# Second layernorm: semaphore counts once the Newton step for rstd2 runs on the Pool engine

A Trainium2 kernel in raw Bass, reviewed for correctness before it was run.

## The reference

~~~python
import numpy as np
import jax
import jax.numpy as jnp
def _softmax(x, axis=-1):
    return jax.nn.softmax(x, axis=axis)
def _gelu(x):
    return jax.nn.gelu(x, approximate=True)
def _silu(x):
    return jax.nn.silu(x)
def _sigmoid(x):
    return jax.nn.sigmoid(x)
def _layernorm(x, axis=-1, eps=1e-05):
    m = jnp.mean(x, axis=axis, keepdims=True)
    v = jnp.var(x, axis=axis, keepdims=True)
    return (x - m) / jnp.sqrt(v + eps)
def _scatter_add(tgt, idx, src, axis=0):
    return tgt.at[idx].add(src)
def _segment_sum(src, seg, n):
    return jax.ops.segment_sum(src, seg, n)
kernel_name = 'mk_xattn_ffn_d1_seqx_r8_7d802f'
def setup_inputs(seed: int=0):
    np.random.seed(seed)
    _w = jnp.asarray
    def _rec_inputs():
        import jax
        import jax.numpy as jnp
        _rk = jax.random.key(seed)
        x = 7.22e-05 + 1 * jax.random.normal(jax.random.fold_in(_rk, 1), (8, 56, 128), jnp.float32)
        _lenS = 56 - jax.random.randint(jax.random.fold_in(_rk, 7), (8,), 0, max(1, 56 // 4) + 1, jnp.int32)
        _lenS2 = 1500 - jax.random.randint(jax.random.fold_in(_rk, 8), (8,), 0, max(1, 1500 // 4) + 1, jnp.int32)
        _ctx_768P = jax.random.normal(jax.random.fold_in(_rk, 11), (8, 16, 96), jnp.float32)
        _ctx_768c = jax.random.dirichlet(jax.random.fold_in(_rk, 511), 0.3 * jnp.ones((16,), jnp.float32), (8, 1500))
        _ctx_768t = jnp.einsum('bsk,bkd->bsd', _ctx_768c, _ctx_768P)
        _ctx_768t = _ctx_768t * jax.lax.rsqrt(jnp.mean(jnp.square(_ctx_768t)) + 1e-12) * 0.953939
        ctx_768 = 2.09791e-05 + 1.00001 * (_ctx_768t + 0.3 * jax.random.normal(jax.random.fold_in(_rk, 611), (8, 1500, 96), jnp.float32))
        return (x, ctx_768)
    x, ctx_768 = _rec_inputs()
    def _L0_xattn_setup():
        import jax, jax.numpy as jnp
        import numpy as np
        HEADS = 8
        DIM_HEAD = 64
        SCALE = DIM_HEAD ** (-0.5)
        key = jax.random.key(seed)
        ks = jax.random.split(key, 7)
        b, n, m = (4, 256, 128)
        qd, cd, inner = (128, 96, HEADS * DIM_HEAD)
        s = lambda fan_in: 1.0 / np.sqrt(fan_in)
        return {'x': jax.random.normal(ks[0], (b, n, qd), jnp.float32), 'context': jax.random.normal(ks[1], (b, m, cd), jnp.float32), 'Wq': jax.random.normal(ks[2], (qd, inner), jnp.float32) * s(qd), 'Wk': jax.random.normal(ks[3], (cd, inner), jnp.float32) * s(cd), 'Wv': jax.random.normal(ks[4], (cd, inner), jnp.float32) * s(cd), 'Wout': jax.random.normal(ks[5], (inner, qd), jnp.float32) * s(inner), 'bout': jax.random.normal(ks[6], (qd,), jnp.float32) * 0.01}
    _L0_xattn_all = _L0_xattn_setup()
    _L0_xattn_in = {k: v for k, v in _L0_xattn_all.items() if k in ('Wq', 'Wk', 'Wv', 'Wout', 'bout')}
    del _L0_xattn_all
    def _L0_ffn_setup():
        import jax, jax.numpy as jnp
        import numpy as np
        QMAX = 127.0
        def _ste_round(v):
            return v + jax.lax.stop_gradient(jnp.round(v) - v)
        def _act_fake_quant(x, clip_factor):
            scale = jax.nn.sigmoid(clip_factor) * jnp.max(jnp.abs(x)) / QMAX
            return jnp.clip(_ste_round(x / scale), -QMAX - 1.0, QMAX) * scale
        def _weight_fake_quant(w):
            scale = jnp.max(jnp.abs(w), axis=1, keepdims=True) / QMAX
            return jnp.clip(_ste_round(w / scale), -QMAX - 1.0, QMAX) * scale
        key = jax.random.key(seed)
        k1, k2, k3, k4 = jax.random.split(key, 4)
        B, S, H, I = (8, 1024, 128, 352)
        return {'x': jax.random.normal(k1, (B, S, H), dtype=jnp.float32), 'clip_x': jnp.full((1,), 4.0, dtype=jnp.float32), 'clip_down': jnp.full((1,), 4.0, dtype=jnp.float32), 'w_gate': jax.random.normal(k2, (I, H), dtype=jnp.float32) * 0.02, 'w_up': jax.random.normal(k3, (I, H), dtype=jnp.float32) * 0.02, 'w_down': jax.random.normal(k4, (H, I), dtype=jnp.float32) * 0.02}
    _L0_ffn_all = _L0_ffn_setup()
    _L0_ffn_in = {k: v for k, v in _L0_ffn_all.items() if k in ('clip_x', 'clip_down', 'w_gate', 'w_up', 'w_down')}
    del _L0_ffn_all
    return {'x': x, 'ctx_768': ctx_768, 'L0_xattn_Wq': _L0_xattn_in['Wq'], 'L0_xattn_Wk': _L0_xattn_in['Wk'], 'L0_xattn_Wv': _L0_xattn_in['Wv'], 'L0_xattn_Wout': _L0_xattn_in['Wout'], 'L0_xattn_bout': _L0_xattn_in['bout'], 'L0_ffn_clip_x': _L0_ffn_in['clip_x'], 'L0_ffn_clip_down': _L0_ffn_in['clip_down'], 'L0_ffn_w_gate': _L0_ffn_in['w_gate'], 'L0_ffn_w_up': _L0_ffn_in['w_up'], 'L0_ffn_w_down': _L0_ffn_in['w_down']}
def reference(x, ctx_768, L0_xattn_Wq, L0_xattn_Wk, L0_xattn_Wv, L0_xattn_Wout, L0_xattn_bout, L0_ffn_clip_x, L0_ffn_clip_down, L0_ffn_w_gate, L0_ffn_w_up, L0_ffn_w_down):
    import jax
    import jax.numpy as jnp
    def _L0_xattn_ref(x, context, Wq, Wk, Wv, Wout, bout):
        import jax, jax.numpy as jnp
        import numpy as np
        HEADS = 8
        DIM_HEAD = 64
        SCALE = DIM_HEAD ** (-0.5)
        b, n, _ = x.shape
        m = context.shape[1]
        q = (x @ Wq).reshape(b, n, HEADS, DIM_HEAD)
        k = (context @ Wk).reshape(b, m, HEADS, DIM_HEAD)
        v = (context @ Wv).reshape(b, m, HEADS, DIM_HEAD)
        sim = jnp.einsum('bihd,bjhd->bhij', q, k) * SCALE
        attn = jax.nn.softmax(sim, axis=-1)
        out = jnp.einsum('bhij,bjhd->bihd', attn, v).reshape(b, n, HEADS * DIM_HEAD)
        return out @ Wout + bout
    def _L0_ffn_ref(x, clip_x, clip_down, w_gate, w_up, w_down):
        import jax, jax.numpy as jnp
        import numpy as np
        QMAX = 127.0
        def _ste_round(v):
            return v + jax.lax.stop_gradient(jnp.round(v) - v)
        def _act_fake_quant(x, clip_factor):
            scale = jax.nn.sigmoid(clip_factor) * jnp.max(jnp.abs(x)) / QMAX
            return jnp.clip(_ste_round(x / scale), -QMAX - 1.0, QMAX) * scale
        def _weight_fake_quant(w):
            scale = jnp.max(jnp.abs(w), axis=1, keepdims=True) / QMAX
            return jnp.clip(_ste_round(w / scale), -QMAX - 1.0, QMAX) * scale
        xq = _act_fake_quant(x, clip_x[0])
        gate = jnp.einsum('bsh,ih->bsi', xq, _weight_fake_quant(w_gate))
        up = jnp.einsum('bsh,ih->bsi', xq, _weight_fake_quant(w_up))
        h = _act_fake_quant(jax.nn.silu(gate) * up, clip_down[0])
        return jnp.einsum('bsi,hi->bsh', h, _weight_fake_quant(w_down))
    x = x + _L0_xattn_ref(_layernorm(x, axis=-1), ctx_768, L0_xattn_Wq, L0_xattn_Wk, L0_xattn_Wv, L0_xattn_Wout, L0_xattn_bout)
    x = x + _L0_ffn_ref(_layernorm(x, axis=-1), L0_ffn_clip_x, L0_ffn_clip_down, L0_ffn_w_gate, L0_ffn_w_up, L0_ffn_w_down)
    return x
_drawn_inputs = setup_inputs
def setup_inputs(seed=0):
    import zlib
    import numpy as np
    out = dict(_drawn_inputs(seed))
    spreads = {}
    factors = {'L0_xattn_bout': 5.997,
     'L0_ffn_w_gate': 5.712,
     'L0_ffn_w_up': 5.062,
     'L0_ffn_w_down': 5.111}
    for name, (base, spread) in spreads.items():
        noise = np.random.default_rng([zlib.crc32(name.encode()), seed]).standard_normal(out[name].shape)
        drawn = base * np.exp(spread * noise) if base else spread * noise
        out[name] = jnp.asarray(drawn.astype(out[name].dtype))
    for name, factor in factors.items():
        out[name] = (out[name] * factor).astype(out[name].dtype)
    return out
~~~

## The kernel before

This version deadlocked:

~~~text
DeadlockException: Deadlock detected!
simulate(): machine quiescent with 29 timeline(s) still parked — deadlock:
  core 0 I-137: parked on SemWait { wait: SyncWait { sync_type: semaphore, id: 148, ant_name: Some("max_made"), wait_mode: sem_ge_imm, wait_value: Some(21), wait_reg: None }, receive_overhead_ns: 0 }
  core 0 I-1457: parked on SemWait { wait: SyncWait { sync_type: semaphore, id: 160, ant_name: Some("ln2_step"), wait_mode: sem_ge_imm, wait_value: Some(5), wait_reg: None }, receive_overhead_ns: 7 }
  core 0 I-1458: parked on DeviceAcquire { device: Engine { engine: DVE, component: WAIT_STAGE }, role: OTHER, parts: DeviceParts { mask: 65535, mode: 0 } }
  core 0 I-1460: parked on DeviceAcquire { device: Engine { engine: DVE, component: WAIT_STAGE }, role: OTHER, parts: DeviceParts { mask: 65535, mode: 0 } }
  core 0 I-1462: parked on DeviceAcquire { device: Engine { engine: DVE, component: WAIT_STAGE }, role: OTHER, parts: DeviceParts { mask: 65535, mode: 0 } }
  core 0 I-1464: parked on DeviceAcquire { device: Engine { engine: DVE, component: WAIT_STAGE }, role: OTHER, parts: DeviceParts { mask: 65535, mode: 0 } }
  core 0 I-1466: parked on DeviceAcquire { device: Engine { engine: DVE, component: WAIT_STAGE }, role: OTHER, parts: DeviceParts { mask: 65535, mode: 0 } }
  core 0 I-1468: parked on DeviceAcquire { device: Engine { engine: DVE, component: WAIT_STAGE }, role: OTHER, parts: DeviceParts { mask: 65535, mode: 0 } }
[cut]
~~~

Parts that the change does not touch are left out, as marked.

~~~python
import concourse.bass as bass
from concourse import mybir
from contextlib import ExitStack
F32 = mybir.dt.float32
F32R = mybir.dt.float32r
BF16 = mybir.dt.bfloat16
I8 = mybir.dt.int8
ACT = mybir.ActivationFunctionType
ALU = mybir.AluOpType
AX = mybir.AxisListType
B, S, D = 8, 56, 128
M, C = 1500, 96
H, DH = 8, 64
F = 352
KT = 125
T = M // KT
HQ = H * S
G = 4
GQ = HQ // G
MC = 500
NM = M // MC
CHUNKS = G * NM
PAIRS = B // 2
TOK = 2 * S
ALLTOK = B * S
LAG = 3
LO_POOL = tuple(range(0, T, 2))
LO_DVE = tuple(range(1, T, 2))
HALF_T = T // 2
THIRD_T = T // 3
FIRST_CHUNK_PLAN = (0, 1, 1, 1, 1, 1, 1, 2, 2, 2)
FULL_HEADS = 3
HP = H // 2
RING = 4
SCALE = DH ** -0.5
EPS = 1e-5
QMAX = 127.0
HALVES = [slice(0, ALLTOK // 2), slice(ALLTOK // 2, ALLTOK)]
FT = [(0, 128), (128, 128), (256, 96)]
# ... lines 40 to 49 left out
def program(nc, x_d, ctxT_d, ctx_d, wqT_d, wkT_d, wvT_d, wout_d, misc_d, wg_d, wu_d, wd_d, out_d):
    stack = ExitStack()
    with stack:
        def sb(name, shape, dt=F32):
            return stack.enter_context(nc.sbuf_tensor(name, shape, dt))
        def ps(name, cols=512, dt=F32):
            return stack.enter_context(nc.psum_tensor(name, [128, cols], dt))
        def sem(name):
            return stack.enter_context(nc.semaphore(name))
# ... lines 59 to 80 left out
        stats2, mv2 = sb("stats2", [TOK, 6]), sb("mv2", [TOK, 2])
        veps2, rstd2, nt2 = sb("veps2", [TOK, 1]), sb("rstd2", [TOK, 1]), sb("nt2", [TOK, 1])
        q_hi = sb("q_hi", [C + 1, B, HQ], F32R)
        q_lo = sb("q_lo", [C, B, HQ], F32R)
# ... lines 85 to 142 left out
        names = """
# ... lines 144 to 147 left out
            max_scored chunk_max_made max_made scored exp_made lo_made lo_dve_made pv_done norm_step attn_made last_attn_made
            projected x1_made x1_kept ln2_step veps2_made pow2_made x_centred xh_made
            w_step w_quantised sig_spread wT_made wT_copied
            xhT_made x1T_made x1T_copied xmax3_step xmax_step xmax_spread xscale_made x8_made x_quantised
# ... lines 152 to 230 left out
        def _(pool):
# ... lines 232 to 292 left out
            for n in range(T * B):
# ... lines 294 to 324 left out
                if b % 2 and b >= 3 and t == 2:
                    p = (b - 3) // 2
                    pool.wait_ge(s.veps2_made, p + 1)
                    pool.tensor_tensor(rstd2[:, :], veps2[:, :], minus_half[:, 0:1], ALU.pow)\
                        .then_inc(s.pow2_made, 1)
                    pool.wait_ge(s.pow2_made, 4 * p + 1)
                    pool.tensor_tensor(nt2[:, :], rstd2[:, :], rstd2[:, :], ALU.mult).then_inc(s.pow2_made, 1)
                    pool.wait_ge(s.pow2_made, 4 * p + 2)
                    pool.tensor_scalar(nt2[:, :], nt2[:, :], veps2[:, :], 3.0, ALU.mult, ALU.subtract)\
                        .then_inc(s.pow2_made, 1)
                    pool.wait_ge(s.pow2_made, 4 * p + 3)
                    pool.tensor_tensor(rstd2[:, :], nt2[:, :], rstd2[:, :], ALU.mult).then_inc(s.pow2_made, 1)
                    pool.wait_ge(s.pow2_made, 4 * p + 4)
            pool.wait_ge(s.veps2_made, PAIRS)
            pool.tensor_tensor(rstd2[:, :], veps2[:, :], minus_half[:, 0:1], ALU.pow).then_inc(s.pow2_made, 1)
            pool.wait_ge(s.silu_made, 3)
            pool.wait_ge(s.up2_made, 1)
# ... lines 342 to 437 left out
                        act.wait_ge(s.wvo_copied, 2)
                    act.activation(p_x[0:KT, 0:HQ], p_s[n % 2][0:KT, 0:HQ], ACT.Exp, scale=SCALE)\
                        .then_inc(s.exp_made, 1)
                if n == 0:
                    split_q(5)
                if b == 0 and t < 2:
                    ctxT1_hi(t + 1)
                if t in (3, 6) and b + 1 < B:
                    split_ctx_hi(b + 1, t // 3 - 1)
                if t in (5, 8, 11) and b + 2 < B:
                    split_ctxT_hi(b + 2, t // 3 - 1)
            act.wait_ge(s.clip_step, 2)
            for k in range(2):
                act.activation(ident_sig[k][:, :], ident[:, :], ACT.Copy, scale=sig127[:, k:k + 1])\
                    .then_inc(s.sig_spread, 1)
            for k, dst in enumerate((wgT[:, :], wuT[:, :], wdT[:, :, :])):
                src = p_mb[k].bitcast(BF16)
                act.wait_ge(s.wT_made, k + 1)
                if k < 2:
                    act.activation(dst, src[:, 0:F], ACT.Copy).then_inc(s.wT_copied, 1)
                else:
                    act.activation(dst[:, 0:2, :], src[:, 0:2 * D].rearrange("p (f n) -> p f n", n=D), ACT.Copy)
                    act.activation(dst[0:96, 2, :], src[0:96, 2 * D:3 * D], ACT.Copy).then_inc(s.wT_copied, 1)
            act.activation(warm[:, :], sig127[0:1, :], ACT.Silu)
            act.wait_ge(s.x1T_made, 1)
            act.activation(x1T[:, :], p_s[0][:, 0:ALLTOK], ACT.Copy).then_inc(s.x1T_copied, 1)
            act.wait_ge(s.xmax_step, 6)
            others = HALVES[1]
            act.activation(x8[:, others], xh_banks[1][:, others], ACT.Copy, scale=xs[:, 2:3]).then_inc(s.x8_made, 1)
            act.wait_ge(s.xscale_made, 1)
            for k, cols in enumerate(HALVES):
                act.wait_ge(s.gate_made, k + 1)
                act.activation(silu[:, 0, cols], g0_banks[k][:, cols], ACT.Silu, scale=xscale[:, 0:1])\
                    .then_inc(s.silu_made, 1)
            act.wait_ge(s.gate_made, 3)
            act.activation(silu[0:96, 2, :], g_banks[2][0:96, 0:ALLTOK], ACT.Silu, scale=xscale[0:96, 2:3])\
                .then_inc(s.silu_made, 1)
            act.wait_ge(s.up_made, 2)
            act.activation(up2[:, HALVES[1]], u2_banks[1][0:96, HALVES[1]], ACT.Identity, scale=xscale[0:96, 5:6])\
                .then_inc(s.up2_made, 1)
            act.wait_ge(s.gate_made, 4)
            act.activation(silu[:, 1, :], g_banks[1][:, 0:ALLTOK], ACT.Silu, scale=xscale[:, 1:2]).then_inc(s.silu_made, 1)
            act.wait_ge(s.h_made, 4)
            act.wait_ge(s.hs_made, 1)
            act.activation(h8[:, 1, :], hh[:, 1, 0:ALLTOK], ACT.Copy, scale=hs[:, 2:3]).then_inc(s.h8_made, 1)
            act.wait_ge(s.h8_made, 1)
            act.activation(hq[:, 1, :], h8[:, 1, :], ACT.Copy).then_inc(s.h1_quantised, 1)
            act.wait_ge(s.y_step, 3)
            act.dma_start(out_d[:, HALVES[1]], y[:, HALVES[1]]).then_inc(s.out_stored, 16)
        @block.vector
        def _(dve):
            dve.memset(filler[:, :], 0.0).then_inc(s.filler_made, 1)
            dve.memset(warm[:, :], 0.0).then_inc(s.warm_made, 1)
            dve.memset(hh[:, 1, ALLTOK:ALLTOK + 2], 0.0)
            dve.memset(wmax[:, :], 1.0).then_inc(s.w_step, 1)
            dve.wait_ge(s.x0_loaded, 16)
            dve.bn_stats(stats[:, 0, :], x_in[:, 0, :]).then_inc(s.ln0_step, 1)
            dve.wait_ge(s.ln0_step, 1)
            dve.bn_aggr(mv[:, 0, :], stats[:, 0, :]).then_inc(s.ln0_step, 1)
            dve.wait_ge(s.ln0_step, 2)
            dve.tensor_scalar(veps[:, 0:1], mv[:, 0, 1:2], EPS, None, ALU.add).then_inc(s.ln0_step, 1)
            dve.wait_ge(s.ln0_step, 3)
            dve.wait_ge(s.pow_made, 1)
            dve.scalar_tensor_tensor(nt[:, 0:1], rstd[:, 0:1], rstd[:, 0:1], veps[:, 0:1], ALU.mult, ALU.mult)\
                .then_inc(s.ln0_step, 1)
            dve.wait_ge(s.ln0_step, 4)
            dve.scalar_tensor_tensor(rstd[:, 0:1], nt[:, 0:1], 3.0, rstd[:, 0:1], ALU.subtract, ALU.mult)\
                .then_inc(s.ln0_step, 1)
            dve.wait_ge(s.ln0_step, 5)
            dve.tensor_scalar(xn[:, 0, :], x_in[:, 0, :], mv[:, 0, 0:1], rstd[:, 0:1],
                              ALU.subtract, ALU.mult).then_inc(s.xn0_made, 1)
            dve.wait_ge(s.x_loaded, 16)
            for p in range(1, PAIRS):
                last = dve.bn_stats(stats[:, p, :], x_in[:, p, :])
            last.then_inc(s.ln_step, 1)
            dve.wait_ge(s.ln_step, 1)
            for p in range(1, PAIRS):
                last = dve.bn_aggr(mv[:, p, :], stats[:, p, :])
            last.then_inc(s.ln_step, 1)
            dve.wait_ge(s.ln_step, 2)
            dve.tensor_scalar(veps[:, 1:PAIRS], mv[:, 1:PAIRS, 1], EPS, None, ALU.add).then_inc(s.ln_step, 1)
            dve.wait_ge(first_ctxT_loaded[0], 16)
            dve.tensor_copy(ctxT_hi[0][0:C, key_piece(0)], ctxT_in[0][:, key_piece(0)]).then_inc(s.ctxT0_hi_made, 1)
            dve.wait_ge(first_ctxT_loaded[1], 16)
            dve.tensor_copy(ctxT_hi[0][0:C, key_piece(1)], ctxT_in[0][:, key_piece(1)]).then_inc(s.ctxT0_rest_made, 1)
            def first_chunk(k):
                dve.wait_ge(s.max_scored, k + 1)
                dve.reduce_max(chunk_max[:, 0, k:k + 1], p_mb[k][0:GQ, 0:MC], AX.X).then_inc(s.first_chunk_made, 1)
            dve.wait_ge(s.ln_step, 3)
            dve.wait_ge(s.pow_made, 2)
            newton(dve, rstd[:, 1:PAIRS], nt[:, 1:PAIRS], veps[:, 1:PAIRS], s.ln_step, 3)
            dve.scalar_tensor_tensor(nt[:, 1:PAIRS], mv[:, 1:PAIRS, 0], -1.0, rstd[:, 1:PAIRS], ALU.mult, ALU.mult)\
                .then_inc(s.shift_made, 1)
            for k in range(NM):
                first_chunk(k)
            dve.wait_ge(s.first_chunk_made, NM)
            dve.reduce_max(maxima[0][:, 0:1], chunk_max[:, 0, :], AX.X).then_inc(s.first_max_made, 1)
            def first_max(g):
                dve.wait_ge(s.max_scored, NM * (g + 1))
                banks = (p_m, p_n)[g % 2][0:GQ, :].rearrange("p (k c) -> p k c", k=NM)
                dve.reduce_max(maxima[0][:, g:g + 1], banks[:, :, 0:MC], AX.XY).then_inc(s.first_max_made, 1)
            def split_q_lo(h):
                dve.wait_ge(s.q_hi_made, h + 1)
                heads_q = slice(h * S, (h + 1) * S)
                dve.tensor_tensor(q_lo[:, 1:B, heads_q],
                                  q_banks[h][0:C, S:ALLTOK].rearrange("p (b i) -> p b i", i=S),
                                  q_hi[0:C, 1:B, heads_q], ALU.subtract).then_inc(s.last_q_lo_made, 1)
            def chunk(b, c):
                dve.wait_ge(s.max_scored, CHUNKS * b + c + 1)
                dve.reduce_max(chunk_max[:, c // NM, c % NM:c % NM + 1], p_mb[c % NM][0:GQ, 0:MC], AX.X)\
                    .then_inc(s.chunk_max_made, 1)
            def group(b, g):
                dve.wait_ge(s.chunk_max_made, CHUNKS * (b - 1) + NM * g + NM)
                dve.reduce_max(maxima[b % 2][:, g:g + 1], chunk_max[:, g, :], AX.X).then_inc(s.max_made, 1)
            for g in range(1, G):
                first_max(g)
            def e_lo_from_psum(n):
                k = n % RING
                dve.wait_ge(s.exp_made, 2 * n + 2)
                dve.tensor_tensor(e_lo[:, k, :], p_x[0:KT, 0:HQ], e_hi[:, k, :], ALU.subtract).then_inc(s.lo_dve_made, 1)
            def normalise(b, par, step):
                done = 5 * b
                if step == 0:
                    dve.wait_ge(s.pv_done, T * b + T)
                    dve.transpose(den_t[:, :], p_o[par][C:128, 0:HQ]).then_inc(s.norm_step, 1)
                elif step == 1:
                    dve.wait_ge(s.norm_step, done + 1)
                    for r in range(0, C, 32):
                        dve.reciprocal(inv_t[r:r + 32, :], den_t[:, :].rearrange("p (k j) -> p k j", j=32)[:, :, 0])\
                            .then_inc(s.norm_step, 1)
                elif step == 2:
                    dve.wait_ge(s.norm_step, done + 4)
                    dve.transpose(inv[:, :], inv_t[:, :].unsqueeze(2).to_broadcast([C, HQ // 32, 32]))\
                        .then_inc(s.norm_step, 1)
                else:
                    dve.wait_ge(s.norm_step, done + 5)
                    dve.tensor_tensor(attn[:, :, par, :], p_o[par][0:C, 0:HQ].rearrange("p (h i) -> p h i", i=S),
                                      inv[:, :].rearrange("p (h i) -> p h i", i=S), ALU.mult)\
                        .then_inc(s.attn_made, 1)
            def normalise_last():
                step = norm_half
                n_blocks = HQ // 64
                halves = [(k, slice(k * (HQ // 2), (k + 1) * (HQ // 2)), slice(k * n_blocks, (k + 1) * n_blocks),
                           slice(k * (H // 2), (k + 1) * (H // 2))) for k in range(2)]
                def columns(k, cols, blocks, heads):
                    dve.transpose(den_t[:, cols], p_o[1][C:128, cols]).then_inc(step[k], 1)
                def invert():
                    for k in range(2):
                        dve.wait_ge(step[k], 1)
                    for r in range(0, C, 32):
                        dve.reciprocal(inv_t[r:r + 32, :], den_t[:, :].rearrange("p (k j) -> p k j", j=32)[:, :, 0])\
                            .then_inc(step[0], 1)
                def rows(k, cols, blocks, heads):
                    dve.wait_ge(step[0], 4)
                    dve.transpose(inv[:, cols], inv_t[:, blocks].unsqueeze(2).to_broadcast([C, n_blocks, 32]))\
                        .then_inc(step[k], 1)
                def scale(k, cols, blocks, heads):
                    dve.wait_ge(step[k], 5 - 3 * k)
                    dve.tensor_tensor(attn[:, heads, 1, :], p_o[1][0:C, cols].rearrange("p (h i) -> p h i", i=S),
                                      inv[:, cols].rearrange("p (h i) -> p h i", i=S), ALU.mult)\
                        .then_inc(s.last_attn_made, 1)
                dve.wait_ge(s.pv_done, T * B)
                columns(*halves[0])
                columns(*halves[1])
                invert()
                for half in halves:
                    rows(*half)
                    scale(*half)
            def residual(p, step):
                if step == 0:
                    dve.wait_ge(s.projected, p + 1)
                    if p == 0:
                        dve.wait_ge(s.xb_made, 1)
                    dve.tensor_tensor(x1_now[:, :], p_o[1][0:TOK, 0:D],
                                      xb[:, p, :], ALU.add)\
                        .then_inc(s.x1_made, 1)
                elif step == 1:
                    dve.wait_ge(s.x1_made, p + 1)
                    dve.bn_stats(stats2[:, :], x1_now[:, :]).then_inc(s.ln2_step, 1)
                elif step == 2:
                    dve.wait_ge(s.ln2_step, 4 * p + 1)
                    dve.tensor_scalar(x1[:, p, :], x1_now[:, :], 1.0, None, ALU.mult).then_inc(s.x1_kept, 1)
                    dve.bn_aggr(mv2[:, :], stats2[:, :]).then_inc(s.ln2_step, 1)
                else:
                    dve.wait_ge(s.ln2_step, 4 * p + 2)
                    dve.tensor_scalar(veps2[:, :], mv2[:, 1:2], EPS, None, ALU.add).then_inc(s.veps2_made, 1)
            def layernorm2(p):
                dve.tensor_scalar(x1_now[:, :], x1_now[:, :], mv2[:, 0:1], None, ALU.subtract)\
                    .then_inc(s.x_centred, 1)
                dve.wait_ge(s.pow2_made, 4 * p + 4)
                dve.wait_ge(s.x_centred, p + 1)
                dve.tensor_scalar(xh[:, p, :], x1_now[:, :], rstd2[:, :], -0.5, ALU.mult, ALU.mult).then_inc(s.xh_made, 1)
            jobs = [(w[0:fn, f, :], q[0:fn, f, :], winv[0:fn, k + f:k + f + 1], slice((k + f) * D, (k + f + 1) * D))
                    for k, w, q in ((0, wg, wg_q), (3, wu, wu_q)) for f, (_, fn) in enumerate(FT)]
            jobs += [(wd[:, :], wd_q[:, :], winv[:, 6:7], slice(6 * D, 6 * D + F))]
            def quantise_weights(step):
                if step == 0:
                    dve.wait_ge(s.ffn_loaded, 80)
                    for k, w in ((0, wg), (3, wu)):
                        dve.reduce_max(wmax[:, k:k + 2], w[:, 0:2, :], AX.X, apply_absolute_value=True)
                        dve.reduce_max(wmax[0:96, k + 2:k + 3], w[0:96, 2, :], AX.X, apply_absolute_value=True)
                    dve.reduce_max(wmax[:, 6:7], wd[:, :], AX.X, apply_absolute_value=True).then_inc(s.w_step, 1)
                elif step == 1:
                    dve.wait_ge(s.w_step, 2)
                    dve.tensor_scalar(wscale[:, :], wmax[:, :], 1.0 / QMAX, None, ALU.mult).then_inc(s.w_step, 1)
                    dve.wait_ge(s.w_step, 3)
                    dve.reciprocal(winv[:, :], wscale[:, :]).then_inc(s.w_step, 1)
                elif step < 4:
                    dve.wait_ge(s.w_step, 4)
                    for w, q, r, cols in (jobs[0:3], jobs[3:])[step - 2]:
                        dve.tensor_scalar(w8[0:w.shape[0], cols], w, r, None, ALU.mult).then_inc(s.w_step, 1)
                else:
                    for n in (range(4), range(4, 7))[step - 4]:
                        w, q, r, cols = jobs[n]
                        dve.wait_ge(s.w_step, 5 + n)
                        dve.tensor_copy(q, w8[0:w.shape[0], cols]).then_inc(s.w_quantised, 1)
            for b in range(B):
                if b == 0:
                    split_q_lo(3)
                    split_q_lo(4)
                for t in range(T):
                    n = T * b + t
                    at = chunks_at(b, t)
                    for nb, c in at:
                        chunk(nb, c)
                        if c % NM == NM - 1:
                            group(nb, c // NM)
                    if b == 0 and t == 1:
                        split_q_lo(5)
                    if b == 0 and t in (2, 3):
                        split_q_lo(t + 4)
                    if n and (n - 1) % T in LO_DVE:
                        e_lo_from_psum(n - 1)
                    if b == 1 and t == 8:
                        dve.wait_ge(s.clip_exp, 1)
                        dve.tensor_scalar(sig127[:, :], sig127[:, :], 1.0, QMAX, ALU.add, ALU.mult)\
                            .then_inc(s.clip_step, 1)
                    if b == 1 and t == 9:
                        dve.wait_ge(s.clip_step, 1)
                        dve.reciprocal(sig127[:, :], sig127[:, :]).then_inc(s.clip_step, 1)
                    if 3 <= t <= 6 and b:
                        normalise(b - 1, (b - 1) % 2, t - 3)
                    if b % 2 == 0 and b and t >= T - 3:
                        for step in ((0,), (1,), (2, 3))[t - (T - 3)]:
                            residual((b - 2) // 2, step)
                    if b % 2 and b >= 3 and t == 9:
                        layernorm2((b - 3) // 2)
                    if b == B - 1 and t % 2:
                        quantise_weights(t // 2)
            e_lo_from_psum(T * B - 1)
            dve.reduce_max(xmax[:, 0:3], xh[:, 0:3, :], AX.X, apply_absolute_value=True).then_inc(s.xmax3_step, 1)
            dve.wait_ge(s.xmax3_step, 1)
            dve.reduce_max(xmax[:, 2:3], xmax[:, 0:3], AX.X).then_inc(s.xmax_step, 1)
            normalise_last()
            dve.wait_ge(s.projected, PAIRS)
            dve.bn_stats(stats2[:, :], p_x[0:TOK, 0:D]).then_inc(s.ln2_step, 1)
            dve.wait_ge(s.ln2_step, 4 * PAIRS - 3)
            dve.bn_aggr(mv2[:, :], stats2[:, :]).then_inc(s.ln2_step, 1)
            dve.wait_ge(s.ln2_step, 4 * PAIRS - 2)
            dve.tensor_scalar(veps2[:, :], mv2[:, 1:2], EPS, None, ALU.add).then_inc(s.veps2_made, 1)
            dve.tensor_scalar(x1_now[:, :], p_x[0:TOK, 0:D], mv2[:, 0:1], None, ALU.subtract).then_inc(s.xmax_step, 1)
            dve.wait_ge(s.xmax_step, 2)
            dve.reduce_max(xmax1[:, :], x1_now[:, :], AX.X, apply_absolute_value=True).then_inc(s.xmax_step, 1)
            dve.wait_ge(s.pow2_made, PAIRS)
            newton_one(dve, rstd2[:, :], nt2[:, :], veps2[:, :], s.ln2_step, 4 * (PAIRS - 1) + 2)
            dve.tensor_scalar(xmax[:, 3:4], xmax1[:, :], rstd2[:, :], -0.5, ALU.mult, ALU.mult).then_inc(s.xmax_step, 1)
            dve.tensor_scalar(xh[:, PAIRS - 1, :], x1_now[:, :], rstd2[:, :], -0.5, ALU.mult, ALU.mult)\
                .then_inc(s.xh_made, 1)
            dve.tensor_copy(x1[:, PAIRS - 1, :], p_x[0:TOK, 0:D]).then_inc(s.x1_kept, 1)
            dve.wait_ge(s.xmax_spread, 1)
            dve.reduce_max(xs[:, 1:2], p_mb[0][:, 0:2 * TOK], AX.X).then_inc(s.xmax_step, 1)
            dve.wait_ge(s.xmax_step, 5)
            dve.reciprocal(xs[:, 2:3], xs[:, 1:2]).then_inc(s.xmax_step, 1)
            dve.tensor_scalar(xscale[:, :], wscale[:, 0:6], xs[:, 1:2], None, ALU.mult).then_inc(s.xscale_made, 1)
            own, others = HALVES
            dve.wait_ge(s.xmax_step, 6)
            dve.wait_ge(s.xhT_made, 1)
            dve.tensor_scalar(x8[:, own], xh_banks[0][:, own], xs[:, 2:3], None, ALU.mult).then_inc(s.xmax_step, 1)
            dve.wait_ge(s.xmax_step, 7)
            dve.tensor_copy(xq[:, own], x8[:, own]).then_inc(s.x_quantised, 1)
            dve.wait_ge(s.x8_made, 1)
            dve.tensor_copy(xq[:, others], x8[:, others]).then_inc(s.x_quantised, 1)
            def multiply(f, cols, n_silu, n_up):
                fn = FT[f][1]
                dve.wait_ge(s.up_made, n_up)
                dve.wait_ge(s.silu_made, n_silu)
                dve.scalar_tensor_tensor(hh[0:fn, f, cols], u_banks[f][0:fn, cols], xscale[0:fn, 3 + f:4 + f],
                                         silu[0:fn, f, cols], ALU.mult, ALU.mult).then_inc(s.h_made, 1)
            def largest(k, f):
                fn = FT[f][1]
                dve.reduce_max(hh[0:fn, 1, ALLTOK + k:ALLTOK + k + 1], hh[0:fn, f, 0:ALLTOK], AX.X,
                               apply_absolute_value=True).then_inc(s.h_step, 1)
            multiply(0, own, 1, 1)
            multiply(0, others, 2, 1)
            multiply(2, own, 3, 2)
            dve.wait_ge(s.h_made, 2)
            largest(0, 0)
            multiply(1, slice(0, ALLTOK), 4, 3)
            dve.wait_ge(s.h_made, 3)
            dve.wait_ge(s.last_h_made, 1)
            largest(1, 2)
            dve.wait_ge(s.h_made, 4)
            dve.wait_ge(s.h_step, 2)
            dve.reduce_max(hmax1[:, :], hh[:, 1, :], AX.X, apply_absolute_value=True).then_inc(s.hmax_ready, 1)
            dve.wait_ge(s.hmax_spread, 1)
            dve.reduce_max(hs[:, 1:2], p_o[0][:, 0:128], AX.X).then_inc(s.h_step, 1)
            dve.wait_ge(s.h_step, 3)
            dve.reciprocal(hs[:, 2:3], hs[:, 1:2]).then_inc(s.hs_made, 1)
            dve.wait_ge(s.hs_made, 1)
            for f in (0, 2):
                fn = FT[f][1]
                dve.tensor_scalar(h8[0:fn, f, :], hh[0:fn, f, 0:ALLTOK], hs[0:fn, 2:3], None, ALU.mult).then_inc(s.h_step, 1)
            for k, f in enumerate((0, 2)):
                fn = FT[f][1]
                dve.wait_ge(s.h_step, 4 + k)
                dve.tensor_copy(hq[0:fn, f, :], h8[0:fn, f, :]).then_inc(s.h_quantised, 1)
            dve.tensor_tensor(hs[:, 0:1], hs[:, 1:2], wscale[:, 6:7], ALU.mult).then_inc(s.y_step, 1)
            dve.wait_ge(s.y_step, 1)
            for k, cols in enumerate(HALVES):
                dve.wait_ge(s.y_made, k + 1)
                dve.scalar_tensor_tensor(y[:, cols], y_banks[k][:, 0:ALLTOK // 2], hs[:, 0:1], x1T[:, cols],
                                         ALU.mult, ALU.add).then_inc(s.y_step, 1)
        @block.tensor
        def _(pe):
            def busy(n, bank):
                for _ in range(n):
                    pe.matmul(bank[:, :], filler[:, :].to_broadcast([128, 128]),
                              filler[:, :].to_broadcast([128, 512]), start=True, stop=True)
            pe.wait_ge(s.filler_made, 1)
            busy(6, p_x)
            for j in range(HP):
                if j % 2 == 0:
                    pe.wait_ge(qk_loaded[j // 2], 32)
                for k in range(2):
                    rows = slice(k * DH, (k + 1) * DH)
                    last = pe.matmul(qk_banks[j // 2][k][:, (j % 2) * C:(j % 2 + 1) * C], wqT[rows, j, :], wkT[rows, j, :],
                                     start=True, stop=True)
                if j % 2:
                    last.then_inc(s.wqk_made, 1)
            pe.wait_ge(s.ident_made, 2)
            pe.wait_ge(s.xn0_made, 1)
            pe.transpose(p_mb[2][:, 0:TOK], xn[:, 0, :], ident[0:TOK, 0:TOK]).then_inc(s.xnT_made, 1)
            busy(2, p_x)
            def first_max_chunks(g):
                pe.wait_ge(s.first_q_hi_made, g + 1)
                if g >= 2:
                    pe.wait_ge(s.first_max_made, g - 1)
                for k in range(NM):
                    if g == 1 and k == 0:
                        pe.wait_ge(s.wqk_copied, 2)
                    if g == 1 and k == 2:
                        pe.wait_ge(s.first_q_full_made, 1)
                    if g == 0:
                        if k == 2:
                            busy(3, p_nb[1])
                        wait_ctxT_hi(pe, 0, k)
                    if g == 2:
                        pe.wait_ge(s.first_chunk_made, NM)
                    pe.matmul((p_mb, p_nb)[g % 2][k][0:GQ, 0:MC], q_hi[0:C, 0, g * GQ:(g + 1) * GQ],
                              ctxT_hi[0][0:C, key_piece(k)], start=True, stop=True).then_inc(s.max_scored, 1)
            def max_chunk(b, c):
                g, k = c // NM, c % NM
                if g == 0:
                    wait_ctxT_hi(pe, b, k)
                if b == 1 and k == 0:
                    pe.wait_ge(s.q_hi_made, 2 * g + 2)
                if b == 1 and c < 3:
                    pe.wait_ge(s.last_q_lo_made, c + 2)
                done = CHUNKS * (b - 1) + c - NM + 1
                if done > 0:
                    pe.wait_ge(s.chunk_max_made, done)
                pe.matmul(p_mb[k][0:GQ, 0:MC], q_hi[0:C, b, g * GQ:(g + 1) * GQ],
                          ctxT_hi[b % 3][0:C, key_piece(k)], start=True, stop=True).then_inc(s.max_scored, 1)
            def scores(n):
                b, t = divmod(n, T)
                if t == 0:
                    wait_ctxT_lo(pe, b)
                    if b == 0:
                        pe.wait_ge(s.first_q_lo_made, 1)
                        pe.wait_ge(s.q_full_made, FULL_HEADS)
                if n == 1:
                    pe.wait_ge(s.last_q_lo_made, 1)
                if n >= 2:
                    pe.wait_ge(s.exp_made, 2 * (n - 1))
                keys = slice(t * KT, (t + 1) * KT)
                o = p_s[n % 2][0:KT, 0:HQ]
                pe.matmul(o, ctxT_lo[b % 2][:, keys], q_hi[0:C, b, :], start=True, stop=False)
                pe.matmul(o, ctxT_hi[b % 3][0:C, keys], q_lo[:, b, :], start=False, stop=False)
                if t == 0:
                    pe.wait_ge(max_moved[b % 2], 16 * G * (b // 2 + 1))
                pe.matmul(o, ctxT_hi[b % 3][:, keys], q_hi[:, b, :], start=False, stop=True).then_inc(s.scored, 1)
            def weighted(n):
                b, t = divmod(n, T)
                k, o = n % RING, p_o[b % 2]
                if t == 0:
                    if b == 1:
                        pe.wait_ge(s.last_q_lo_made, H - FULL_HEADS)
                    elif b >= 2:
                        pe.wait_ge(s.attn_made, b - 1)
                    if b % 2 and b > 2:
                        pe.wait_ge(s.x1_made, (b - 1) // 2)
                    if b == 2:
                        pe.wait_ge(s.wvo_copied, 2)
                if t % THIRD_T == 0:
                    pe.wait_ge(s.ctx_lo_made, 3 * b + t // THIRD_T + 1)
                pe.wait_ge(s.exp_made, 2 * n + 1)
                pe.matmul(o[:, 0:HQ], ctx_hi[b % 2][:, t, :], e_hi[:, k, :], start=(t == 0), stop=False,
                          skip_group_check=True)
                pe.matmul(o[0:C, 0:HQ], ctx_lo[b % 2][:, t, :], e_hi[:, k, :], start=False, stop=False,
                          skip_group_check=True)
                if t in LO_POOL:
                    pe.wait_ge(s.lo_made, lo_before(n, LO_POOL) + 1)
                else:
                    pe.wait_ge(s.lo_dve_made, lo_before(n, LO_DVE) + 1)
                pe.matmul(o[:, 0:HQ], ctx_hi[b % 2][:, t, :], e_lo[:, k, :], start=False, stop=(t == T - 1),
                          skip_group_check=True).then_inc(s.pv_done, 1)
            def project(p):
                pe.wait_ge(s.attn_made, 2 * p + 2)
                for h in range(H):
                    last = pe.matmul(p_o[1][0:TOK, 0:D], attn[:, h, :, :].rearrange("c b i -> c (b i)"), wvo[:, h % 2, h // 2, :],
                                     start=(h == 0), stop=(h == H - 1))
                last.then_inc(s.projected, 1)
            def project_last(p):
                pe.wait_ge(s.lo_dve_made, len(LO_DVE) * B)
                pe.wait_ge(s.x1_made, p)
                pe.matmul(p_x[0:TOK, 0:D], ident[0:TOK, 0:TOK], xb[:, p, :], start=True, stop=False)
                for h in range(H):
                    pe.wait_ge(s.last_attn_made, 1 + h // 4)
                    last = pe.matmul(p_x[0:TOK, 0:D], attn[:, h, :, :].rearrange("c b i -> c (b i)"), wvo[:, h % 2, h // 2, :],
                                     start=False, stop=(h == H - 1))
                last.then_inc(s.projected, 1)
            def weights_vo():
                pe.wait_ge(s.vo_loaded, 32)
                pe.wait_ge(s.attn_made, 1)
                pe.wait_ge(s.lo_dve_made, lo_before(T + 9, LO_DVE))
                for j in range(HP):
                    for k, bank in enumerate((p_o[0], p_x)):
                        rows = slice(k * DH, (k + 1) * DH)
                        last = pe.matmul(bank[0:C, j * D:(j + 1) * D], wvT[rows, j, :], wout[rows, j, :],
                                         start=True, stop=True)
                last.then_inc(s.wvo_made, 1)
            def transpose_weights(k):
                o = p_mb[k].bitcast(BF16)
                for f, (f0, fn) in enumerate(FT):
                    if k < 2:
# ... lines 883 to 1012 left out
def newton(dve, r, t, v, step, n):
# ... lines 1014 to 1018 left out
    dve.wait_ge(step, n + 3)
def newton_one(dve, r, t, v, step, n):
    dve.scalar_tensor_tensor(t, r, r, v, ALU.mult, ALU.mult).then_inc(step, 1)
    dve.wait_ge(step, n + 1)
    dve.scalar_tensor_tensor(r, t, 3.0, r, ALU.subtract, ALU.mult).then_inc(step, 1)
    dve.wait_ge(step, n + 2)
def kernel(x, ctx_768, L0_xattn_Wq, L0_xattn_Wk, L0_xattn_Wv, L0_xattn_Wout, L0_xattn_bout,
# ... lines 1026 to 1046 left out
    args = [nc.dram_tensor(k, v.shape, mybir.dt.from_np(v.dtype), kind="ExternalInput").ap() for k, v in arrays.items()]
    out = nc.dram_tensor("out_d", (D, ALLTOK), F32, kind="ExternalOutput").ap()
# ... lines 1049 to 1053 left out
~~~

## The change

The first three token pairs refine the second layernorm's reciprocal square root on Pool, and the last pair still does so on the vector engine. The vector engine therefore raises `ln2_step` twice per pair instead of four times, while Pool raises `pow2_made` four times per pair. The change recounts the vector engine's waits to match, in `residual`, in the last pair's statistics, in the wait on Pool's power and in the base passed to `newton_one`.

~~~diff
--- before.py
+++ after.py
@@ -614,13 +614,13 @@
                 elif step == 1:
                     dve.wait_ge(s.x1_made, p + 1)
                     dve.bn_stats(stats2[:, :], x1_now[:, :]).then_inc(s.ln2_step, 1)
                 elif step == 2:
-                    dve.wait_ge(s.ln2_step, 4 * p + 1)
+                    dve.wait_ge(s.ln2_step, 2 * p + 1)
                     dve.tensor_scalar(x1[:, p, :], x1_now[:, :], 1.0, None, ALU.mult).then_inc(s.x1_kept, 1)
                     dve.bn_aggr(mv2[:, :], stats2[:, :]).then_inc(s.ln2_step, 1)
                 else:
-                    dve.wait_ge(s.ln2_step, 4 * p + 2)
+                    dve.wait_ge(s.ln2_step, 2 * p + 2)
                     dve.tensor_scalar(veps2[:, :], mv2[:, 1:2], EPS, None, ALU.add).then_inc(s.veps2_made, 1)
             def layernorm2(p):
                 dve.tensor_scalar(x1_now[:, :], x1_now[:, :], mv2[:, 0:1], None, ALU.subtract)\
                     .then_inc(s.x_centred, 1)
@@ -690,17 +690,17 @@
             dve.reduce_max(xmax[:, 2:3], xmax[:, 0:3], AX.X).then_inc(s.xmax_step, 1)
             normalise_last()
             dve.wait_ge(s.projected, PAIRS)
             dve.bn_stats(stats2[:, :], p_x[0:TOK, 0:D]).then_inc(s.ln2_step, 1)
-            dve.wait_ge(s.ln2_step, 4 * PAIRS - 3)
+            dve.wait_ge(s.ln2_step, 2 * PAIRS - 1)
             dve.bn_aggr(mv2[:, :], stats2[:, :]).then_inc(s.ln2_step, 1)
-            dve.wait_ge(s.ln2_step, 4 * PAIRS - 2)
+            dve.wait_ge(s.ln2_step, 2 * PAIRS)
             dve.tensor_scalar(veps2[:, :], mv2[:, 1:2], EPS, None, ALU.add).then_inc(s.veps2_made, 1)
             dve.tensor_scalar(x1_now[:, :], p_x[0:TOK, 0:D], mv2[:, 0:1], None, ALU.subtract).then_inc(s.xmax_step, 1)
             dve.wait_ge(s.xmax_step, 2)
             dve.reduce_max(xmax1[:, :], x1_now[:, :], AX.X, apply_absolute_value=True).then_inc(s.xmax_step, 1)
-            dve.wait_ge(s.pow2_made, PAIRS)
-            newton_one(dve, rstd2[:, :], nt2[:, :], veps2[:, :], s.ln2_step, 4 * (PAIRS - 1) + 2)
+            dve.wait_ge(s.pow2_made, 4 * (PAIRS - 1) + 1)
+            newton_one(dve, rstd2[:, :], nt2[:, :], veps2[:, :], s.ln2_step, 2 * PAIRS)
             dve.tensor_scalar(xmax[:, 3:4], xmax1[:, :], rstd2[:, :], -0.5, ALU.mult, ALU.mult).then_inc(s.xmax_step, 1)
             dve.tensor_scalar(xh[:, PAIRS - 1, :], x1_now[:, :], rstd2[:, :], -0.5, ALU.mult, ALU.mult)\
                 .then_inc(s.xh_made, 1)
             dve.tensor_copy(x1[:, PAIRS - 1, :], p_x[0:TOK, 0:D]).then_inc(s.x1_kept, 1)
~~~

## The check

The check is the build for the chip, then a run in the instruction-level simulator with its race detector on. The run must end, and the outputs must be finite and agree with the reference within bounds. The ways it can end:

A. it passes
B. a data race: two accesses to the same memory (SBUF, PSUM or DRAM) that nothing orders, a PSUM bank conflict among them
C. a semaphore race: a wait that different increments can meet, or an increment or clear that is not ordered with a wait and can change what the wait sees
D. deadlock or hang: instructions wait on each other for ever, whether the build finds the cycle, the simulator stops, or the run times out
E. NaN or inf turns up in an output or on the way
F. wrong values: finite, but they differ from the reference by more than the check allows
G. a read of memory that was never written or still holds another tile's data, or an access out of bounds
H. the build refuses the kernel: no space, an operand or instruction that the hardware rules do not allow, or a check of the builder such as low-precision accumulation
I. the chip stops the program with an error

## The review, before the run

The riskiest part is the count of each semaphore, so each was recounted over all trips.

**`ln2_step`.** In the code shown only DVE raises it.
- `residual(p, ...)` runs at b = 2, 4, 6, so p = 0, 1, 2. Step 1 (`bn_stats`) and step 2 (`bn_aggr`) add one each.
- Before pair p the value is 2p. `bn_stats` makes 2p+1 and `bn_aggr` makes 2p+2. The new waits `2 * p + 1` and `2 * p + 2` are exactly these.
- After three pairs it is 6. The last `bn_stats` gives 7 = `2 * PAIRS - 1`, and `bn_aggr` gives 8 = `2 * PAIRS`.
- `newton_one(..., 2 * PAIRS)` raises it to 9 and 10 and waits for 9 and 10.
- The old p = 1 wait for 5 against a value of 3 is the reported park on `ln2_step`. It is gone.

**`pow2_made`.** In the code shown only Pool raises it.
- Four increments at each of b = 3, 5, 7 give 12, with Pool waiting on 4p+1 to 4p+4 between dependent operations.
- The power after the loop makes 13. The new wait `4 * (PAIRS - 1) + 1` is 13. The old `PAIRS` would have passed at 4, before the last power.
- `layernorm2(p)` waits for 4p+4, the finished Newton result.

**`veps2_made`.** There is one increment per pair from DVE, and Pool waits for p+1 and finally for 4. These match.

**Reuse of `veps2`, `rstd2`, `nt2`.**
- DVE rewrites `veps2` for pair p+1 only after `layernorm2(p)` has waited for 4p+4, so Pool's reads are finished.
- Pool rewrites `rstd2` only after `veps2_made` reaches p+2. DVE raises that after its read of `rstd2` in `layernorm2(p)`, in queue order.
- DVE's last `newton_one` touches `nt2` and `rstd2` after 13, behind all Pool writes.
- Its read of `veps2` is ordered by DVE's increment, Pool's wait for 4 and DVE's wait for 13.

**`x1_now`, `mv2`, `stats2`.** All are written and read on DVE. The wait `2 * p + 2` in step 3 covers `mv2` for `layernorm2`. `x_centred` reaches p+1 before `xh` is computed.

**`xh[:, 2, :]` into `reduce_max(xmax[:, 0:3], xh[:, 0:3, :])`.** This place looks weakest, because DVE never waits on `xh_made`.
- The write is at b = 7, t = 9. The `w_step` waits after it concern earlier increments and give no order.
- At t = 10 DVE raises `lo_dve_made` for tile 9. ACT must see that before it writes `p_x` again for tile 11, and `e_lo_from_psum(T*B-1)` then waits for that exponential. This chain closes the hazard if the ACT wait, which lies in omitted lines, is the usual ring wait.

**`xmax1`.** Its own `xmax_step` increment (3) is not awaited before the `xmax[:, 3:4]` operation. The `ln2_step` waits for 9 and 10 follow it in DVE's queue and order it.

**`xmax_step`.** The increments run 1 to 7, and the shown waits for 2, 5, 6 and 7 match.

**Deadlock.**
- Pool at (2p+3, t = 2) waits for DVE at (2p+2, t = 11).
- DVE there needs `projected` p+1, which needs `attn_made` 2p+2 from t = 6. None of these needs later Pool work.
- DVE at (2p+3, t = 9) waits for Pool at t = 2. The earlier run passed this pattern for p = 0, and pairs 1 and 2 repeat it.
- At the tail, `project_last` needs `x1_made` = 3, and there are three residuals. `projected` reaches 4, then `veps2_made` 4, then `pow2_made` 13. No cycle appears.

**Numerics.** Pool computes (v·r² − 3)·r, and `layernorm2` multiplies by −0.5. That is the standard Newton form, and `newton_one` leaves the same sign. `xmax[:, 3:4]` comes out positive.

**Build rules.** The change alters only wait constants, and the previous version already built and ran well into the simulation. The Pool operands `rstd2`, `nt2` and `veps2` are in SBUF.

The least trust goes to the tail after b = 4, which the deadlocked run never reached, and to omitted lines that could still use an old count.

Chances: A 0.86, B 0.04, C 0.02, D 0.04, E 0.005, F 0.025, G 0.005, H 0.004, I 0.001.

Forecast: A

## The result

The version passed the check. It also gave the right result on a Trainium2 chip.

## Why

**What the earlier run fixes.** The earlier version stopped with a wait for `ln2_step` at 5. By the old formula `4 * p + 1`, that is pair p = 1 in `residual` step 2, which the loop places at b = 4, t = 11.

In the code printed, only the vector engine raises `ln2_step`, once from `bn_stats` and once from `bn_aggr` for each pair before the tail. Pair 0 left it at 2, and pair 1's `bn_stats`, earlier in code order, made it 3. The next raise is pair 1's `bn_aggr`, which stands after the wait in the same queue. So the wait stood ahead of the only instructions that could raise the count.

Pair 0 could not show this, because `4 * p + 1` and `2 * p + 1` are both 1 at p = 0, and the `+ 2` forms are both 2.

The parked `max_made` wait for 21 fits as a consequence. `group` raises that semaphore on the same stalled engine, but the listing is cut and `chunks_at` is not printed, so this link is not proved.

**`ln2_step` now.** Before pair p the value is 2p. `bn_stats` makes 2p+1, which guards `stats2` for `bn_aggr`. `bn_aggr` makes 2p+2, which guards `mv2` for the `veps2` write.
- Three pairs leave 6, and the tail raises 7 and 8, matching `2 * PAIRS - 1` and `2 * PAIRS`.
- `newton_one(..., 2 * PAIRS)` then raises and awaits 9 and 10.
- The old base, `4 * (PAIRS - 1) + 2` = 14, would have waited for 15 with the count at 9, ahead of the raise to 10: a second stop (not run).
- A base of 6 would be the opposite slip. Its waits for 7 and 8 are already met, so `rstd2` would be computed from `nt2` with no wait for its completion (not run). The Trainium skill, page "VectorE: DVE Perf Modes", reports stale reads for some such back-to-back uses on one engine.

**`pow2_made` in the tail.** Pool raises it four times at each of b = 3, 5, 7, giving 12, and once after the loop, giving 13. The new `dve.wait_ge(s.pow2_made, 4 * (PAIRS - 1) + 1)` asks for exactly 13. The old threshold of 4 was already met by pair 0, so nothing in it ordered Pool's last power before the vector engine's use of `rstd2`. That slip was not run on its own.

**Buffers shared by Pool and the vector engine.** There is one copy each of `veps2`, `rstd2` and `nt2`.
- `layernorm2(p)` waits for `4 * p + 4`, so Pool has finished with `veps2` before pair p+1 rewrites it.
- Pool's next power waits for `veps2_made` at p+2. The vector engine raises that after its read of `rstd2` in `layernorm2(p)`, in queue order.
- At the tail, Pool waits for `veps2_made` at 4 and the vector engine for 13, so the handover is ordered in both directions.

**Numerics.** Both paths form (v·r² − 3)·r and multiply by −0.5 later, so the last pair and the first three have the same sign and scale.

**What is not settled.** The change altered several constants together, so no run separates their effects. The order of the `xh` write for pair 2 against the later `reduce_max` over `xh[:, 0:3, :]` rests partly on ScalarE lines left out. The passing run shows no reported race there, but does not show which wait supplies the order.

## On a chip

A simulator pass alone leaves open real engine timing and the chip's own rounding of Pool's `ALU.pow`; this version also gave the right result on a Trainium2 chip. That sameness of engine does not protect a read after a write on silicon rests on the Trainium skill, page "VectorE: DVE Perf Modes"; for the rounding of `pow`, nothing beyond that one result is shown.

## The review in hindsight

The forecast was right. The step that decided it was the recount of `ln2_step`: "Before pair p the value is 2p", carried through to 6, then 7 and 8, then 9 and 10 inside `newton_one`. It tied the old wait for 5 against a value of 3 to the reported park, and showed that every later printed wait on `ln2_step` has its raise ahead of it.

The second useful step was to check the opposite danger, a threshold that is too low. The review saw that the old `PAIRS` on `pow2_made` "would have passed at 4, before the last power", a fault that the earlier deadlock hid because that line was never reached.

It also said openly that the order of `xh[:, 2, :]` depended on an omitted ACT wait. That place, at b = 7, lies in the stretch after b = 4 to which the review gives the least trust.

## What to carry to other kernels

When instructions move from one engine to another, recount every semaphore either engine raises, and follow each wait to the last trip and the tail. A wrong multiplier on the trip number cannot show at trip 0, so work out trip 1 with numbers. Check both directions: a threshold above the count that can be reached while the wait still stands stops the kernel, even if it is below the final total, while one that earlier trips have already met orders nothing in the present trip. A deadlock hides the waits that were not reached, so count those behind the reported one as well.
